# First version of a hand-synchronised adaLN block: ALiBi attention, top-1 experts and one shared PSUM side bank, scheduled in (g, k) places across five engines

A Trainium2 kernel in raw Bass, reviewed for correctness before it was run.

## The reference

~~~python
import numpy as np
import jax
import jax.numpy as jnp
def _softmax(x, axis=-1):
    return jax.nn.softmax(x, axis=axis)
def _gelu(x):
    return jax.nn.gelu(x, approximate=True)
def _silu(x):
    return jax.nn.silu(x)
def _sigmoid(x):
    return jax.nn.sigmoid(x)
def _layernorm(x, axis=-1, eps=1e-05):
    m = jnp.mean(x, axis=axis, keepdims=True)
    v = jnp.var(x, axis=axis, keepdims=True)
    return (x - m) / jnp.sqrt(v + eps)
def _scatter_add(tgt, idx, src, axis=0):
    return tgt.at[idx].add(src)
def _segment_sum(src, seg, n):
    return jax.ops.segment_sum(src, seg, n)
kernel_name = 'mk_adaln_d1_jaxref_r8_5af3c6'
def setup_inputs(seed: int=0):
    np.random.seed(seed)
    _w = jnp.asarray
    def _L0_attn_setup():
        import jax, jax.numpy as jnp
        import numpy as np
        B, T, D_MODEL, N_HEADS = (2, 256, 128, 16)
        key = jax.random.key(seed)
        ks = jax.random.split(key, 5)
        w_scale = 0.02
        return {'x': jax.random.normal(ks[0], (B, T, D_MODEL), jnp.float32), 'Wq': jax.random.normal(ks[1], (D_MODEL, D_MODEL), jnp.float32) * w_scale, 'Wk': jax.random.normal(ks[2], (D_MODEL, D_MODEL), jnp.float32) * w_scale, 'Wv': jax.random.normal(ks[3], (D_MODEL, D_MODEL), jnp.float32) * w_scale, 'Wo': jax.random.normal(ks[4], (D_MODEL, D_MODEL), jnp.float32) * w_scale}
    _L0_attn_in = _L0_attn_setup()
    def _L0_ffn_setup():
        import jax, jax.numpy as jnp
        import numpy as np
        B, S, H, E = (2, 1024, 128, 8)
        SCALE = 0.5
        key = jax.random.key(seed)
        k1, k2 = jax.random.split(key)
        x = jax.random.normal(k1, (B, S, H), dtype=jnp.float32)
        gate_w = jax.random.normal(k2, (E, H), dtype=jnp.float32) * 0.02
        coeff = SCALE * (1.0 + 0.05 * jnp.arange(E, dtype=jnp.float32))
        expert_w = coeff[:, None, None] * jnp.eye(H, dtype=jnp.float32)
        return {'x': x, 'gate_w': gate_w, 'expert_w': expert_w}
    _L0_ffn_in = _L0_ffn_setup()
    _L0_c = _w((lambda *s: np.random.randn(*s).astype(np.float32) * 0.05)(4, 128))
    _L0_wmod = _w((lambda *s: np.random.randn(*s).astype(np.float32) * 0.05)(128, 6 * 128) * 128 ** (-0.5))
    _d = {'L0_attn_x': _L0_attn_in['x'], 'L0_attn_Wq': _L0_attn_in['Wq'], 'L0_attn_Wk': _L0_attn_in['Wk'], 'L0_attn_Wv': _L0_attn_in['Wv'], 'L0_attn_Wo': _L0_attn_in['Wo'], 'L0_ffn_gate_w': _L0_ffn_in['gate_w'], 'L0_ffn_expert_w': _L0_ffn_in['expert_w'], 'L0_c': _L0_c, 'L0_wmod': _L0_wmod}
    _x0 = _d['L0_attn_x']
    _d['L0_attn_x'] = jax.random.normal(jax.random.fold_in(jax.random.key(seed), 1), (4, 512, 128), dtype=_x0.dtype)
    del _x0
    return _d
def reference(L0_attn_x, L0_attn_Wq, L0_attn_Wk, L0_attn_Wv, L0_attn_Wo, L0_ffn_gate_w, L0_ffn_expert_w, L0_c, L0_wmod):
    def _L0_attn_ref(x, Wq, Wk, Wv, Wo):
        import jax, jax.numpy as jnp
        import numpy as np
        B, T, D_MODEL, N_HEADS = (2, 256, 128, 16)
        Bv, Tv, _ = x.shape
        H = N_HEADS
        D = D_MODEL // H
        q = (x @ Wq.T).reshape(Bv, Tv, H, D).transpose(0, 2, 1, 3)
        k = (x @ Wk.T).reshape(Bv, Tv, H, D).transpose(0, 2, 1, 3)
        v = (x @ Wv.T).reshape(Bv, Tv, H, D).transpose(0, 2, 1, 3)
        scale = jnp.sqrt(jnp.asarray(D, jnp.float32))
        scores = jnp.einsum('bhqd,bhkd->bhqk', q, k) / scale
        slopes = jnp.asarray([2.0 ** (-8.0 * h / H) for h in range(1, H + 1)], jnp.float32)
        pos = jnp.arange(Tv)
        dist = jnp.abs(pos[None, :] - pos[:, None]).astype(jnp.float32)
        bias = -dist[None, :, :] * slopes[:, None, None]
        causal_mask = jnp.triu(jnp.ones((Tv, Tv), dtype=bool), 1)
        bias = jnp.where(causal_mask[None, :, :], -jnp.inf, bias)
        scores = scores + bias[None]
        attn = jax.nn.softmax(scores, axis=-1)
        out = jnp.einsum('bhqk,bhkd->bhqd', attn, v)
        out = out.transpose(0, 2, 1, 3).reshape(Bv, Tv, D_MODEL)
        return out @ Wo.T
    def _L0_ffn_ref(x, gate_w, expert_w):
        import jax, jax.numpy as jnp
        import numpy as np
        B, S, H, E = (2, 1024, 128, 8)
        SCALE = 0.5
        scores = jnp.einsum('bsh,eh->bse', x, gate_w)
        chosen = jnp.argmax(scores, axis=-1)
        onehot = jax.nn.one_hot(chosen, gate_w.shape[0], dtype=x.dtype)
        expert_out = jnp.einsum('bsh,efh->bsef', x, expert_w)
        return x + jnp.einsum('bsef,bse->bsf', expert_out, onehot)
    x = L0_attn_x
    mod = (_silu(L0_c) @ L0_wmod).reshape(L0_c.shape[0], 6, 1, -1)
    sa, ca, ga, sb, cb, gb = (mod[:, 0], mod[:, 1], mod[:, 2], mod[:, 3], mod[:, 4], mod[:, 5])
    ga = (2 * (ga >= 0) - 1) * jnp.maximum(jnp.abs(ga), 0.25)
    gb = (2 * (gb >= 0) - 1) * jnp.maximum(jnp.abs(gb), 0.25)
    h = _layernorm(x, axis=-1) * (1 + ca) + sa
    x = x + ga * _L0_attn_ref(h, L0_attn_Wq, L0_attn_Wk, L0_attn_Wv, L0_attn_Wo)
    h = _layernorm(x, axis=-1) * (1 + cb) + sb
    x = x + gb * _L0_ffn_ref(h, L0_ffn_gate_w, L0_ffn_expert_w)
    return x
_drawn_inputs = setup_inputs
def setup_inputs(seed=0):
    import zlib
    import numpy as np
    out = dict(_drawn_inputs(seed))
    spreads = {}
    factors = {'L0_attn_Wq': 8.0,
     'L0_attn_Wk': 8.0,
     'L0_attn_Wv': 8.0,
     'L0_attn_Wo': 8.0,
     'L0_ffn_gate_w': 4.057}
    for name, (base, spread) in spreads.items():
        noise = np.random.default_rng([zlib.crc32(name.encode()), seed]).standard_normal(out[name].shape)
        drawn = base * np.exp(spread * noise) if base else spread * noise
        out[name] = jnp.asarray(drawn.astype(out[name].dtype))
    for name, factor in factors.items():
        out[name] = (out[name] * factor).astype(out[name].dtype)
    return out
~~~

## The kernel

A first version; none has passed the check yet.

The kernel computes the whole block for four batches in one pass. Attention scores come from stacked bf16 split products that carry the ALiBi and mask rows. Pass A finds row maxima, pass B recomputes shifted scores for the exponentials, and a packed matmul forms values and row sums. All remaining transposes and the query, key, value, output and gate projections share one PSUM bank, `side`, in a fixed order of uses, spread over the places of the main loop so that neighbouring batches overlap.

~~~python
import concourse.bass as bass
from concourse import mybir
from contextlib import ExitStack
def adaln_block(nc, x, wqT, wkT, wvT, woT, gwT, ewT, cT, wmod, qrows, krows, ident, identb, causal,
                choose, order, out):
    f32, bf16, i32 = mybir.dt.float32, mybir.dt.bfloat16, mybir.dt.int32
    ALU, ACT, AX = mybir.AluOpType, mybir.ActivationFunctionType, mybir.AxisListType
    B, T, D = x.shape
    H = 16
    DH = D // H
    E = gwT.shape[1]
    TT = T // 128
    PAIRS = H // 2
    QUADS = H // 4
    NP = B * PAIRS
    EPS = 1e-5
    R_BIAS, R_PROD, R_MAX, R_MASK = 0, 6, 54, 56
    R_END = 63
    QPART = [0, 0, 0, 1, 1, 2]
    KPART = [0, 1, 2, 0, 1, 0]
    LAG = 3
    AB, BB = 3, 2
    PW = 1280
    BSTEP = [[(t, t, 128, 128 * t) for t in range(TT)],
             [(0, 1, 384, 0), (2, 3, 128, 384)],
             [(1, 2, 256, 0)]]
    ASTEP = [[(3, 512, 0)], [(2, 384, 0), (0, 128, 384)], [(1, 256, 0)]]
    WIDTH = [512, 512, 256]
    P_AT = [0, 512, 1024]
    SIDE = {(0, 2): [("gate_onehot", 2)],
            (1, 0): [("mask0", 2)], (1, 1): [("mask1", 2)], (1, 2): [("mask2", 2)],
            (2, 0): [("mask3", 2)], (2, 2): [("mask4", 2), ("norm1", -1)],
            (3, 0): [("mask5", 2)], (3, 1): [("mask6", 2)], (3, 2): [("mask7", 2), ("query", -1)],
            (4, 1): [("key", -1)], (4, 2): [("attn", 1)],
            (5, 0): [("outproj", 1)], (5, 1): [("expert_back", 2)], (5, 2): [("attn_back", 1)],
            (6, 2): [("norm2", 1)], (7, 0): [("value", -1)], (7, 1): [("gate", 1)]}
    LAST = 8 * (B + 1) + 5 + 1
    def tasks(g, k):
        found = []
        if g < 0:
            return [(name, 0) for name in ("norm1", "query", "key", "value")] if k == 0 else []
        if g % 2 == 0 and k == 0 and 0 <= g // 2 - 3 < NP // 2:
            found.append(("heads_back", g // 2 - 3))
        if g % 2 == 0 and k == 1 and 0 <= g // 2 - 1 < NP // 2:
            found.append(("maxima", g // 2 - 1))
        for name, ahead in SIDE.get((g % 8, k), []):
            b = g // 8 - ahead
            if 0 <= b < B and not (ahead == -1 and b == 0):
                found.append((name, b))
        return found
    PLACES = [(-1, 0)] + [(g, k) for g in range(LAST) for k in range(3)]
    BY_DVE = {"heads_back", "attn_back", "gate", "expert_back"} | {f"mask{e}" for e in range(E)}
    USES = [t for p in PLACES for t in tasks(*p)]
    USE = {t: n for n, t in enumerate(USES)}
    def emptied(n):
        dve = sum(name in BY_DVE for name, _ in USES[:n])
        return dve, n - dve
    def by_dve(name, n):
        return emptied(USE[name, n] + 1)[0]
    def by_act(name, n):
        return emptied(USE[name, n] + 1)[1]
    NORMS = [("norm1", 0)]
    for g in range(LAST):
        for k in range(3):
            if g % 8 == 0 and k == 1 and g // 8 + 1 < B:
                NORMS.append(("norm1", g // 8 + 1))
            NORMS += [("norm2", b) for name, b in tasks(g, k) if name == "attn_back"]
    ctx = ExitStack()
    with ctx:
        def sb(name, shape, dt=f32):
            return ctx.enter_context(nc.sbuf_tensor(name, shape, dt))
        def pb(name):
            return ctx.enter_context(nc.psum_tensor(name, [128, 512], f32))
        def sem(name):
            return ctx.enter_context(nc.semaphore(name))
        wq_sb, wk_sb, wv_sb, wo_sb = (sb(n, [D, D]) for n in ("wq_sb", "wk_sb", "wv_sb", "wo_sb"))
        gw_sb = sb("gw_sb", [D, E])
        ew_in = sb("ew_in", [D, E, D])
        ew_sb = sb("ew_sb", [D, E, D])
        wmod_sb = sb("wmod_sb", [D, 6 * D])
        ident_sb = sb("ident_sb", [128, 128])
        identb_sb = sb("identb_sb", [128, 128], bf16)
        causal_sb = sb("causal_sb", [128, 512])
        choose_sb = sb("choose_sb", [E, E, 128], bf16)
        order_sb = sb("order_sb", [128, E])
        c_sb, c_exp, c_silu = sb("c_sb", [D, B]), sb("c_exp", [D, B]), sb("c_silu", [D, B])
        mod_sb = sb("mod_sb", [D, 6, B])
        gates = sb("gates", [D, 2, B])
        gate_sign, gate_size = sb("gate_sign", [D, 2, B]), sb("gate_size", [D, 2, B])
        x_sb = sb("x_sb", [128, B, TT, D])
        stats = sb("stats", [128, TT, 6])
        meanvar = sb("meanvar", [128, TT, 2])
        var_eps = sb("var_eps", [128, TT])
        half_bits = sb("half_bits", [128, TT], i32)
        rstd = sb("rstd", [128, TT])
        newton = sb("newton", [128, TT])
        normed = sb("normed", [128, TT, D])
        hT = sb("hT", [D, T])
        proj = sb("proj", [128, 2, T])
        rest = sb("rest", [128, 2, T])
        parts = sb("parts", [128, 2, 3, T], bf16)
        q_stack = [sb(f"q_stack{i}", [128, PAIRS * T], bf16) for i in range(2)]
        k_stack = [sb(f"k_stack{i}", [128, PAIRS * T], bf16) for i in range(2)]
        v_aug = sb("v_aug", [128, 2, TT, H, 32])
        junk = sb("junk", [128, 512], bf16)
        maxima = sb("maxima", [128, 2, TT, 4])
        neg_max = sb("neg_max", [128, 2, TT, 4, 2], bf16)
        maxT = sb("maxT", [8, 2, T], bf16)
        probs = sb("probs", [128, 2, 4, PW])
        headsT = sb("headsT", [128, T])
        inv_sum = sb("inv_sum", [128, TT, 4])
        attn = sb("attn", [128, TT, D])
        attnT = sb("attnT", [D, T])
        backT = sb("backT", [D, 2, T])
        x1 = sb("x1", [128, 2, TT, D])
        h2T = sb("h2T", [D, T])
        top = sb("top", [128, TT])
        is_top = sb("is_top", [128, TT, E])
        rank = sb("rank", [128, TT, E])
        onehot = sb("onehot", [128, TT, E], bf16)
        onehotT = sb("onehotT", [E, T], bf16)
        masked = sb("masked", [D, 2, T])
        result = sb("result", [128, TT, D])
        scratch = nc.dram_tensor("parts_scratch", [B, 2, 3, 128, T], bf16).ap()
        a_bank = [pb(f"a_bank{i}") for i in range(AB)]
        b_bank = [pb(f"b_bank{i}") for i in range(BB)]
        v_bank = pb("v_bank")
        e_bank = pb("e_bank")
        side = pb("side")
        loaded_x = sem("loaded_x")
        loaded_c = sem("loaded_c")
        loaded_w = sem("loaded_w")
        loaded_rows = sem("loaded_rows")
        v_cleared = sem("v_cleared")
        experts_ready = sem("experts_ready")
        silu_exp = sem("silu_exp")
        silu_done = sem("silu_done")
        mod_summed = sem("mod_summed")
        mod_copied = sem("mod_copied")
        mod_ready = sem("mod_ready")
        rsqrt_begun = sem("rsqrt_begun")
        norm_done = sem("norm_done")
        side_filled = sem("side_filled")
        side_by_dve = sem("side_by_dve")
        side_by_act = sem("side_by_act")
        parts_done = sem("parts_done")
        parts_stored = [sem(f"parts_stored{i}") for i in range(2)]
        stacked = [sem(f"stacked{i}") for i in range(2)]
        a_filled = sem("a_filled")
        a_emptied = sem("a_emptied")
        b_filled = sem("b_filled")
        b_emptied = sem("b_emptied")
        maxima_split = sem("maxima_split")
        max_rows = [sem(f"max_rows{i}") for i in range(2)]
        zeroed = sem("zeroed")
        v_filled = sem("v_filled")
        v_emptied = sem("v_emptied")
        onehot_ready = sem("onehot_ready")
        experts_fed = sem("experts_fed")
        e_emptied = sem("e_emptied")
        stored = sem("stored")
        dve_step = sem("dve_step")
        pool_step = sem("pool_step")
        LOADED_W = 16 * 13
        block = ctx.enter_context(nc.Block())
        @block.sync
        def _(sp):
            sp.dma_start(c_sb[:, :], cT).then_inc(loaded_c, 16)
            for t in range(TT):
                sp.dma_start(x_sb[:, 0, t, :], x[0, 128 * t:128 * t + 128, :]).then_inc(loaded_x, 16)
            for dst, src in ((wmod_sb[:, :], wmod), (ident_sb[:, :], ident), (wq_sb[:, :], wqT),
                             (wk_sb[:, :], wkT), (wv_sb[:, :], wvT), (causal_sb[:, :], causal),
                             (identb_sb[:, :], identb), (ew_in[:, :, :], ewT), (wo_sb[:, :], woT),
                             (gw_sb[:, :], gwT), (choose_sb[:, :, :], choose), (order_sb[:, :], order)):
                sp.dma_start(dst, src).then_inc(loaded_w, 16)
            for i in range(2):
                for par in range(2):
                    at = 64 * par
                    sp.dma_start(q_stack[i][at:at + R_PROD, :], qrows[par, 0:R_PROD, :]).then_inc(loaded_rows, 16)
                    sp.dma_start(k_stack[i][at:at + R_PROD, :], krows[par, 0:R_PROD, :]).then_inc(loaded_rows, 16)
                    sp.dma_start(k_stack[i][at + R_MAX:at + R_END, :], krows[par, R_PROD:, :]).then_inc(loaded_rows, 16)
                    sp.dma_start(q_stack[i][at + R_MASK:at + R_END, :], qrows[par, R_PROD:, :]).then_inc(loaded_rows, 16)
                if i == 0:
                    sp.dma_start(x_sb[:, 1:B, :, :], x[1:B].rearrange("b (t p) d -> p b t d", p=128)).then_inc(loaded_w, 16)
            def stack(b):
                for s, st in ((0, q_stack[b % 2]), (1, k_stack[b % 2])):
                    sp.wait_ge(parts_done, 2 * b + s + 1)
                    for n in range(3):
                        sp.dma_start(scratch[b, s, n], parts[:, s, n, :]).then_inc(parts_stored[s], 16)
                    if b >= 2 and s == 0:
                        sp.wait_ge(b_filled, 3 * PAIRS * 2 * (b - 1))
                    sp.wait_ge(parts_stored[s], 48 * (b + 1))
                    for n, part in enumerate(KPART if s else QPART):
                        for par in range(2):
                            at = 64 * par + R_PROD + DH * n
                            src = scratch[b, s, part, 64 * par:64 * par + 64, :]
                            sp.dma_start(st[at:at + DH, :], src.rearrange("(d j) t -> d (j t)", d=DH))\
                              .then_inc(stacked[b % 2], 16)
            for g, k in PLACES:
                for name, n in tasks(g, k):
                    if name == "maxima":
                        sp.wait_ge(side_by_act, by_act(name, n))
                        for c in range(4):
                            pair = (4 * n + c) // 2 % PAIRS
                            at = 64 * (c % 2) + R_MAX
                            dst = q_stack[n // QUADS % 2][at:at + 2, pair * T:(pair + 1) * T]
                            sp.dma_start(dst, maxT[2 * c:2 * c + 2, n % 2, :]).then_inc(max_rows[n % 2], 16)
                    if name == "key":
                        stack(n)
                    if name == "expert_back":
                        sp.wait_ge(side_by_dve, by_dve(name, n))
                        sp.dma_start(out[n].rearrange("(t p) d -> p t d", p=128), result[:, :, :]).then_inc(stored, 16)
            sp.wait_ge(stored, 16 * B)
        @block.gpsimd
        def _(pool):
            steps = [0]
            def link(ins):
                steps[0] += 1
                ins.then_inc(pool_step, 1)
                pool.wait_ge(pool_step, steps[0])
            def norm(n, src):
                pool.wait_ge(rsqrt_begun, n + 1)
                for _ in range(3):
                    link(nc.gpsimd.tensor_tensor(newton[:, :], rstd[:, :], rstd[:, :], ALU.mult))
                    link(nc.gpsimd.tensor_tensor(newton[:, :], newton[:, :], var_eps[:, :], ALU.mult))
                    link(nc.gpsimd.tensor_scalar(newton[:, :], newton[:, :], -0.5, 1.5, ALU.mult, ALU.add))
                    link(nc.gpsimd.tensor_tensor(rstd[:, :], rstd[:, :], newton[:, :], ALU.mult))
                if n >= 1:
                    pool.wait_ge(side_filled, USE[NORMS[n - 1]] + 1)
                for t in range(TT):
                    last = nc.gpsimd.tensor_scalar(normed[:, t, :], src[:, t, :], meanvar[:, t, 0:1],
                                                   rstd[:, t:t + 1], ALU.subtract, ALU.mult)
                last.then_inc(norm_done, 1)
            def split(s, b):
                pool.wait_ge(side_by_act, by_act("key" if s else "query", b))
                if b >= 1:
                    pool.wait_ge(parts_stored[s], 48 * b)
                part = parts[:, s, :, :]
                link(nc.gpsimd.tensor_scalar(part[:, 0, :], proj[:, s, :], 1.0, None, ALU.mult))
                link(nc.gpsimd.tensor_tensor(rest[:, s, :], proj[:, s, :], part[:, 0, :], ALU.subtract))
                link(nc.gpsimd.tensor_scalar(part[:, 1, :], rest[:, s, :], 1.0, None, ALU.mult))
                nc.gpsimd.tensor_tensor(part[:, 2, :], rest[:, s, :], part[:, 1, :], ALU.subtract)\
                    .then_inc(parts_done, 1)
            nc.gpsimd.memset(v_aug[:, :, :, :, :], 0.0).then_inc(v_cleared, 1)
            pool.wait_ge(v_cleared, 1)
            nc.gpsimd.memset(v_aug[:, :, :, :, DH:DH + 1], 1.0).then_inc(v_cleared, 1)
            norms = 0
            norm(norms, x_sb[:, 0, :, :])
            norms += 1
            split(0, 0)
            split(1, 0)
            pool.wait_ge(loaded_w, LOADED_W)
            nc.gpsimd.tensor_tensor(ew_sb[:, :, :], ew_in[:, :, :],
                                    ident_sb[:, :].unsqueeze(1).broadcast_to([128, E, 128]), ALU.add)\
                .then_inc(experts_ready, 1)
            for g in range(LAST):
                for k in range(3):
                    if k == 0 and 0 <= g - LAG < NP:
                        pair = g - LAG
                        for par in range(2):
                            pool.wait_ge(b_emptied, 6 * pair + par + 1)
                            diag = probs[:, pair // 2 % 2, 2 * (pair % 2) + par, 0:512]\
                                .rearrange("p (t q) -> p t q", t=TT)
                            nc.gpsimd.affine_select(out=diag, in_=diag, compare_op=ALU.is_ge, fill=0.0, base=0,
                                                    pattern=[[0, TT], [1, 128]], channel_multiplier=-1)\
                                .then_inc(zeroed, 1)
                    if g % 8 == 0 and k == 1 and g // 8 + 1 < B:
                        norm(norms, x_sb[:, g // 8 + 1, :, :])
                        norms += 1
                    for name, b in tasks(g, k):
                        if name == "query":
                            split(0, b)
                        if name == "key":
                            split(1, b)
                        if name == "attn_back":
                            norm(norms, x1[:, b % 2, :, :])
                            norms += 1
        @block.tensor
        def _(pe):
            def fill(task):
                dve, act = emptied(USE[task])
                if dve:
                    pe.wait_ge(side_by_dve, dve)
                if act:
                    pe.wait_ge(side_by_act, act)
            def turned(dst, src, idn, n=TT):
                for t in range(n):
                    last = nc.tensor.transpose(dst[:, 128 * t:128 * t + 128], src(t), idn)
                return last
            def feed_expert(e, b):
                pe.wait_ge(side_by_dve, by_dve(f"mask{e}", b))
                if e == 0:
                    pe.wait_ge(experts_ready, 1)
                    if b >= 1:
                        pe.wait_ge(e_emptied, b)
                nc.tensor.matmul(e_bank[:, :], ew_sb[:, e, :], masked[:, e % 2, :], start=(e == 0),
                                 stop=(e == E - 1)).then_inc(experts_fed, 1)
            def task(name, n):
                if name.startswith("mask"):
                    e = int(name[4:])
                    if e >= 1:
                        feed_expert(e - 1, n)
                fill((name, n))
                if name == "norm1" or name == "norm2":
                    pe.wait_ge(norm_done, NORMS.index((name, n)) + 1)
                    last = turned(side, lambda t: normed[:, t, :], ident_sb[:, :])
                if name in ("query", "key", "value"):
                    pe.wait_ge(side_by_act, by_act("norm1", n))
                if name == "query":
                    last = nc.tensor.matmul(side[:, :], wq_sb[:, :], hT[:, :], start=True, stop=True)
                if name == "key":
                    last = nc.tensor.matmul(side[:, :], wk_sb[:, :], hT[:, :], start=True, stop=True)
                if name == "value":
                    for t in range(TT):
                        last = nc.tensor.matmul(side[:, 128 * t:128 * t + 128], hT[:, 128 * t:128 * t + 128],
                                                wv_sb[:, :], start=True, stop=True)
                if name == "maxima":
                    pe.wait_ge(maxima_split, n + 1)
                    last = turned(side[0:8, 0:256].bitcast(bf16),
                                  lambda t: neg_max[:, n % 2, t, :, :].rearrange("p c s -> p (c s)"), identb_sb[:, :])
                if name == "heads_back":
                    pe.wait_ge(v_emptied, n + 1)
                    last = turned(side, lambda t: headsT[:, 128 * t:128 * t + 128], ident_sb[:, :])
                if name == "attn":
                    pe.wait_ge(side_by_dve, by_dve("heads_back", QUADS * n + QUADS - 1))
                    last = turned(side, lambda t: attn[:, t, :], ident_sb[:, :])
                if name == "outproj":
                    pe.wait_ge(side_by_act, by_act("attn", n))
                    last = nc.tensor.matmul(side[:, :], wo_sb[:, :], attnT[:, :], start=True, stop=True)
                if name == "attn_back":
                    pe.wait_ge(side_by_act, by_act("outproj", n))
                    last = turned(side, lambda t: backT[:, 0, 128 * t:128 * t + 128], ident_sb[:, :])
                if name == "gate":
                    pe.wait_ge(side_by_act, by_act("norm2", n))
                    for t in range(TT):
                        last = nc.tensor.matmul(side[:, E * t:E * t + E], h2T[:, 128 * t:128 * t + 128],
                                                gw_sb[:, :], start=True, stop=True)
                if name == "gate_onehot":
                    pe.wait_ge(onehot_ready, n + 1)
                    last = turned(side[0:E, 0:256].bitcast(bf16), lambda t: onehot[:, t, :], identb_sb[:, :])
                if name.startswith("mask"):
                    pe.wait_ge(side_by_act, by_act("gate_onehot", n))
                    last = nc.tensor.matmul(side[:, :], choose_sb[:, e, :], onehotT[:, :], start=True, stop=True)
                if name == "expert_back":
                    pe.wait_ge(e_emptied, n + 1)
                    last = turned(side, lambda t: backT[:, 1, 128 * t:128 * t + 128], ident_sb[:, :])
                last.then_inc(side_filled, 1)
            def pass_a(g, k):
                b, pair = divmod(g, PAIRS)
                if pair == 0 and k == 0:
                    pe.wait_ge(stacked[b % 2], 16 * 24 * (b // 2 + 1))
                    pe.wait_ge(loaded_rows, 16 * 16)
                for par in range(2):
                    n = 6 * g + 2 * k + par
                    if n >= AB:
                        pe.wait_ge(a_emptied, n - AB + 1)
                    rows = slice(64 * par, 64 * par + R_MAX)
                    for t, keys, at in ASTEP[k]:
                        q0 = pair * T + 128 * t
                        last = nc.tensor.matmul(a_bank[n % AB][:, at:at + keys], q_stack[b % 2][rows, q0:q0 + 128],
                                                k_stack[b % 2][rows, pair * T:pair * T + keys], start=True, stop=True)
                    last.then_inc(a_filled, 1)
            def pass_b(g, k):
                b, pair = divmod(g, PAIRS)
                if k == 0 and g % 2 == 0:
                    pe.wait_ge(max_rows[g // 2 % 2], 64 * (g // 4 + 1))
                for par in range(2):
                    n = 6 * g + 2 * k + par
                    if n >= BB:
                        pe.wait_ge(b_emptied, n - BB + 1)
                    rows = slice(64 * par, 64 * par + (R_END if k == 0 else R_MASK))
                    for kt, qt, cols, at in BSTEP[k]:
                        q0, k0 = pair * T + 128 * qt, pair * T + 128 * kt
                        last = nc.tensor.matmul(b_bank[n % BB][:, at:at + cols], k_stack[b % 2][rows, k0:k0 + 128],
                                                q_stack[b % 2][rows, q0:q0 + cols], start=True, stop=True)
                    last.then_inc(b_filled, 1)
            def values(u):
                b, quad = divmod(u, QUADS)
                pe.wait_ge(b_emptied, 12 * (u + 1))
                pe.wait_ge(zeroed, 4 * (u + 1))
                pe.wait_ge(side_by_act, by_act("value", b))
                if u >= 1:
                    pe.wait_ge(v_emptied, u)
                for s in range(3):
                    for kt, qt, cols, at in BSTEP[s]:
                        for c in range(4):
                            last = nc.tensor.matmul(v_bank[32 * c:32 * c + 32, 128 * qt:128 * qt + cols],
                                                    v_aug[:, b % 2, kt, 4 * quad + c, :],
                                                    probs[:, u % 2, c, P_AT[s] + at:P_AT[s] + at + cols],
                                                    start=(s == 0 and kt == 0), stop=(s == 2),
                                                    tile_position=(0, 32 * c))
                last.then_inc(v_filled, 1)
            pe.wait_ge(loaded_w, LOADED_W)
            pe.wait_ge(silu_done, 1)
            for j in range(6):
                last = nc.tensor.matmul(e_bank[:, B * j:B * j + B], wmod_sb[:, D * j:D * j + D], c_silu[:, :],
                                        start=True, stop=True)
            last.then_inc(mod_summed, 1)
            for g, k in PLACES:
                for name, n in tasks(g, k):
                    task(name, n)
                    if name == f"mask{E - 1}":
                        feed_expert(E - 1, n)
                if 0 <= g < NP:
                    pass_a(g, k)
                if k == 1 and g % 2 == 1 and 0 <= (g - 5) // 2 < NP // 2:
                    values((g - 5) // 2)
                if 0 <= g - LAG < NP:
                    pass_b(g - LAG, k)
        @block.scalar
        def _(act):
            def task(name, n):
                if name in BY_DVE:
                    return
                act.wait_ge(side_filled, USE[name, n] + 1)
                if name == "norm1":
                    if n == 0:
                        act.wait_ge(mod_ready, 1)
                    ins = nc.scalar.activation(hT[:, :], side[:, :], ACT.Identity, bias=mod_sb[:, 0, n:n + 1],
                                               scale=mod_sb[:, 1, n:n + 1])
                if name in ("query", "key"):
                    s = int(name == "key")
                    if n >= 1:
                        act.wait_ge(parts_done, 2 * (n - 1) + s + 1)
                    ins = nc.scalar.activation(proj[:, s, :], side[:, :], ACT.Copy,
                                               scale=1.0 if s else float(DH) ** -0.5)
                if name == "value":
                    act.wait_ge(v_cleared, 2)
                    if n >= 2:
                        act.wait_ge(v_filled, QUADS * (n - 1))
                    ins = nc.scalar.activation(v_aug[:, n % 2, :, :, 0:DH],
                                               side[:, :].rearrange("p (t h d) -> p t h d", t=TT, h=H), ACT.Copy)
                if name == "maxima":
                    if n >= 2:
                        act.wait_ge(max_rows[n % 2], 64 * (n // 2))
                    ins = nc.scalar.activation(maxT[:, n % 2, :], side[0:8, 0:256].bitcast(bf16), ACT.Copy)
                if name == "attn":
                    ins = nc.scalar.activation(attnT[:, :], side[:, :], ACT.Copy)
                if name == "outproj":
                    ins = nc.scalar.activation(backT[:, 0, :], side[:, :], ACT.Copy, scale=gates[:, 0, n:n + 1])
                if name == "norm2":
                    if n >= 1:
                        act.wait_ge(side_by_dve, by_dve(f"mask{E - 1}", n - 1))
                    ins = nc.scalar.activation(h2T[:, :], side[:, :], ACT.Identity, bias=mod_sb[:, 3, n:n + 1],
                                               scale=mod_sb[:, 4, n:n + 1])
                if name == "gate_onehot":
                    ins = nc.scalar.activation(onehotT[:, :], side[0:E, 0:256].bitcast(bf16), ACT.Copy)
                ins.then_inc(side_by_act, 1)
            def exps(g, k):
                u = g // 2
                for par in range(2):
                    n = 6 * g + 2 * k + par
                    act.wait_ge(b_filled, n + 1)
                    if u >= 2 and g % 2 == 0 and k == 0 and par == 0:
                        act.wait_ge(v_filled, u - 1)
                    nc.scalar.activation(probs[:, u % 2, 2 * (g % 2) + par, P_AT[k]:P_AT[k] + WIDTH[k]],
                                         b_bank[n % BB][:, 0:WIDTH[k]], ACT.Exp).then_inc(b_emptied, 1)
            act.wait_ge(loaded_c, 16)
            nc.scalar.activation(c_exp[:, :], c_sb[:, :], ACT.Exp, scale=-1.0).then_inc(silu_exp, 1)
            act.wait_ge(mod_summed, 1)
            nc.scalar.activation(mod_sb[:, :, :], e_bank[:, 0:6 * B].rearrange("p (j b) -> p j b", j=6), ACT.Copy)\
                .then_inc(mod_copied, 1)
            for g, k in PLACES:
                if 0 <= g - LAG < NP:
                    exps(g - LAG, k)
                if k == 1 and g % 2 == 1 and 0 <= (g - 5) // 2 < NP // 2:
                    u = (g - 5) // 2
                    act.wait_ge(v_filled, u + 1)
                    if u >= 1:
                        act.wait_ge(side_by_dve, by_dve("heads_back", u - 1))
                    nc.scalar.activation(headsT[:, :], v_bank[:, :], ACT.Copy).then_inc(v_emptied, 1)
                for name, n in tasks(g, k):
                    task(name, n)
                if (g % 8, k) == (4, 0) and 0 <= g // 8 - 2 < B:
                    b = g // 8 - 2
                    act.wait_ge(experts_fed, E * (b + 1))
                    nc.scalar.activation(backT[:, 1, :], e_bank[:, :], ACT.Copy, scale=gates[:, 1, b:b + 1])\
                        .then_inc(e_emptied, 1)
        @block.vector
        def _(dve):
            steps = [0]
            def link(ins):
                steps[0] += 1
                ins.then_inc(dve_step, 1)
                dve.wait_ge(dve_step, steps[0])
            def begin_norm(n, src):
                if n >= 1:
                    dve.wait_ge(norm_done, n)
                for t in range(TT):
                    last = nc.vector.bn_stats(stats[:, t, :], src[:, t, :])
                link(last)
                for t in range(TT):
                    last = nc.vector.bn_aggr(meanvar[:, t, :], stats[:, t, :])
                link(last)
                link(nc.vector.tensor_scalar(var_eps[:, :], meanvar[:, :, 1], EPS, None, ALU.add))
                link(nc.vector.tensor_scalar(half_bits[:, :], var_eps[:, :].bitcast(i32), 1, None,
                                             ALU.logical_shift_right))
                nc.vector.tensor_scalar(rstd[:, :].bitcast(i32), half_bits[:, :], -1.0, float(0x5F3759DF),
                                        ALU.mult, ALU.add).then_inc(rsqrt_begun, 1)
            def task(name, n):
                if name not in BY_DVE:
                    return
                dve.wait_ge(side_filled, USE[name, n] + 1)
                if name == "heads_back":
                    b, quad = divmod(n, QUADS)
                    if quad == 0 and b >= 1:
                        dve.wait_ge(side_by_act, by_act("attn", b - 1))
                    got = side[:, :].rearrange("p (t c w) -> p t c w", t=TT, c=4)
                    link(nc.vector.reciprocal(inv_sum[:, :, :], got[:, :, :, DH]))
                    dst = attn[:, :, 32 * quad:32 * quad + 32].rearrange("p t (c d) -> p t c d", c=4)
                    nc.vector.tensor_tensor(dst, got[:, :, :, 0:DH],
                                            inv_sum[:, :, :].unsqueeze(3).broadcast_to([128, TT, 4, DH]),
                                            ALU.mult).then_inc(side_by_dve, 1)
                if name == "attn_back":
                    nc.vector.tensor_tensor(x1[:, n % 2, :, :], side[:, :].rearrange("p (t d) -> p t d", t=TT),
                                            x_sb[:, n, :, :], ALU.add).then_inc(side_by_dve, 1)
                if name == "gate":
                    got = side[:, 0:TT * E].rearrange("p (t e) -> p t e", t=TT)
                    link(nc.vector.reduce_max(top[:, :], got, AX.X))
                    nc.vector.tensor_tensor(is_top[:, :, :], got, top[:, :].unsqueeze(2).broadcast_to([128, TT, E]),
                                            ALU.is_equal).then_inc(side_by_dve, 1)
                    dve.wait_ge(side_by_dve, by_dve(name, n))
                    link(nc.vector.tensor_tensor(rank[:, :, :], is_top[:, :, :],
                                                 order_sb[:, :].unsqueeze(1).broadcast_to([128, TT, E]), ALU.mult))
                    link(nc.vector.reduce_max(top[:, :], rank[:, :, :], AX.X))
                    nc.vector.tensor_tensor(onehot[:, :, :], rank[:, :, :],
                                            top[:, :].unsqueeze(2).broadcast_to([128, TT, E]), ALU.is_equal)\
                        .then_inc(onehot_ready, 1)
                if name.startswith("mask"):
                    e = int(name[4:])
                    if E * n + e >= 2:
                        dve.wait_ge(experts_fed, E * n + e - 1)
                    nc.vector.tensor_tensor(masked[:, e % 2, :], side[:, :], h2T[:, :], ALU.mult)\
                        .then_inc(side_by_dve, 1)
                if name == "expert_back":
                    if n >= 1:
                        dve.wait_ge(stored, 16 * n)
                    nc.vector.tensor_tensor(result[:, :, :], side[:, :].rearrange("p (t d) -> p t d", t=TT),
                                            x1[:, n % 2, :, :], ALU.add).then_inc(side_by_dve, 1)
            def pass_a_max(g, k):
                u = g // 2
                for par in range(2):
                    n = 6 * g + 2 * k + par
                    c = 2 * (g % 2) + par
                    dve.wait_ge(a_filled, n + 1)
                    for t, keys, at in ASTEP[k]:
                        last = nc.vector.tensor_tensor_reduce(
                            out=junk[:, 0:keys], in0=a_bank[n % AB][:, at:at + keys], in1=causal_sb[:, T - keys:T],
                            scale=1.0, scalar=-3.0e38, op0=ALU.add, op1=ALU.max,
                            accum_out=maxima[:, u % 2, t, c:c + 1])
                    last.then_inc(a_emptied, 1)
                if g % 2 == 1 and k == 2:
                    dve.wait_ge(a_emptied, 6 * (g + 1))
                    if u >= 2:
                        dve.wait_ge(side_filled, USE["maxima", u - 2] + 1)
                    hi, lo = neg_max[:, u % 2, :, :, 0], neg_max[:, u % 2, :, :, 1]
                    link(nc.vector.tensor_scalar(hi, maxima[:, u % 2, :, :], -1.0, None, ALU.mult))
                    nc.vector.scalar_tensor_tensor(out=lo, in0=maxima[:, u % 2, :, :], scalar=-1.0, in1=hi,
                                                   op0=ALU.mult, op1=ALU.subtract).then_inc(maxima_split, 1)
            dve.wait_ge(loaded_x, 16 * TT)
            begin_norm(0, x_sb[:, 0, :, :])
            dve.wait_ge(silu_exp, 1)
            link(nc.vector.tensor_scalar(c_exp[:, :], c_exp[:, :], 1.0, None, ALU.add))
            link(nc.vector.reciprocal(c_exp[:, :], c_exp[:, :]))
            nc.vector.tensor_tensor(c_silu[:, :], c_exp[:, :], c_sb[:, :], ALU.mult).then_inc(silu_done, 1)
            dve.wait_ge(mod_copied, 1)
            for i in range(2):
                nc.vector.tensor_scalar(gate_sign[:, i, :], mod_sb[:, 3 * i + 2, :], 0.0, 2.0, ALU.is_ge, ALU.mult)
                link(nc.vector.tensor_scalar(gate_size[:, i, :], mod_sb[:, 3 * i + 2, :], -1.0, None, ALU.mult))
                link(nc.vector.tensor_tensor(gate_size[:, i, :], gate_size[:, i, :], mod_sb[:, 3 * i + 2, :], ALU.max))
                link(nc.vector.tensor_scalar(gate_size[:, i, :], gate_size[:, i, :], 0.25, None, ALU.max))
                link(nc.vector.scalar_tensor_tensor(out=gates[:, i, :], in0=gate_sign[:, i, :], scalar=-1.0,
                                                    in1=gate_size[:, i, :], op0=ALU.add, op1=ALU.mult))
                last = nc.vector.tensor_scalar(mod_sb[:, 3 * i + 1, :], mod_sb[:, 3 * i + 1, :], 1.0, None, ALU.add)
            last.then_inc(mod_ready, 1)
            dve.wait_ge(loaded_w, LOADED_W)
            norms = 1
            for g, k in PLACES:
                if 0 <= g < NP:
                    pass_a_max(g, k)
                for name, n in tasks(g, k):
                    task(name, n)
                    if name == "attn_back":
                        dve.wait_ge(side_by_dve, by_dve(name, n))
                        begin_norm(norms, x1[:, n % 2, :, :])
                        norms += 1
                if g >= 0 and g % 8 == 0 and k == 0 and g // 8 + 1 < B:
                    begin_norm(norms, x_sb[:, g // 8 + 1, :, :])
                    norms += 1
def constants(B=4, T=512, H=16, E=8):
    import ml_dtypes
    import numpy as np
    bf = ml_dtypes.bfloat16
    PAIRS = H // 2
    pos = (np.arange(T) - T // 2).astype(bf)
    block = np.arange(T) % 128 // 16
    qrows = np.zeros((2, 13, PAIRS, T), bf)
    krows = np.zeros((2, 15, PAIRS, T), bf)
    for par in range(2):
        for pair in range(PAIRS):
            left = np.float32(2.0 ** (-8.0 * (2 * pair + par + 1) / H))
            for n in range(3):
                part = bf(left)
                left = np.float32(left - np.float32(part))
                qrows[par, 2 * n, pair] = part
                qrows[par, 2 * n + 1, pair] = pos
                krows[par, 2 * n, pair] = pos
                krows[par, 2 * n + 1, pair] = -part
    krows[:, 6:8] = 1.0
    for s in range(1, 8):
        qrows[:, 5 + s, :, :] = (block < s).astype(bf)
        krows[:, 7 + s, :, :] = np.where(block == s, -16384.0, 0.0).astype(bf)
    causal = np.zeros((128, T), np.float32)
    causal[:, T - 128:] = np.where(np.arange(128)[None, :] > np.arange(128)[:, None], -1e30, 0.0)
    choose = np.zeros((E, E, 128), bf)
    for e in range(E):
        choose[e, e, :] = 1.0
    return {"qrows": qrows.reshape(2, 13, -1), "krows": krows.reshape(2, 15, -1),
            "ident": np.eye(128, dtype=np.float32), "identb": np.eye(128).astype(bf), "causal": causal,
            "choose": choose, "order": np.tile(np.arange(E, 0, -1, dtype=np.float32), (128, 1))}
def kernel(L0_attn_x, L0_attn_Wq, L0_attn_Wk, L0_attn_Wv, L0_attn_Wo, L0_ffn_gate_w, L0_ffn_expert_w, L0_c, L0_wmod):
    import numpy as np
    import concourse.bacc as bacc
    from concourse import mybir as mb
    from concourse.bass_utils import run_bass_kernel_spmd
    feature = np.array([(2 * pair + par) * 8 + d for par in range(2) for d in range(8) for pair in range(8)])
    arrays = {
        "x": L0_attn_x,
        "wqT": L0_attn_Wq[feature].T,
        "wkT": L0_attn_Wk[feature].T,
        "wvT": L0_attn_Wv.T,
        "woT": L0_attn_Wo.T,
        "gwT": L0_ffn_gate_w.T,
        "ewT": L0_ffn_expert_w.transpose(2, 0, 1),
        "cT": L0_c.T,
        "wmod": L0_wmod,
    }
    arrays = {k: np.ascontiguousarray(v) for k, v in {**arrays, **constants()}.items()}
    nc = bacc.Bacc("TRN2", target_bir_lowering=False, num_devices=1)
    args = [nc.dram_tensor(k, a.shape, mb.dt.from_np(a.dtype), kind="ExternalInput").ap() for k, a in arrays.items()]
    out = nc.dram_tensor("out", L0_attn_x.shape, mb.dt.float32, kind="ExternalOutput").ap()
    adaln_block(nc, *args, out)
    r = run_bass_kernel_spmd(nc, [arrays], core_ids=[0])
    return r.results[0]["out"]
~~~

## The check

The check is the build for the chip, then a run in the instruction-level simulator with its race detector on. The run must end, and the outputs must be finite and agree with the reference within bounds. The ways it can end:

A. it passes
B. a data race: two accesses to the same memory (SBUF, PSUM or DRAM) that nothing orders, a PSUM bank conflict among them
C. a semaphore race: a wait that different increments can meet, or an increment or clear that is not ordered with a wait and can change what the wait sees
D. deadlock or hang: instructions wait on each other for ever, whether the build finds the cycle, the simulator stops, or the run times out
E. NaN or inf turns up in an output or on the way
F. wrong values: finite, but they differ from the reference by more than the check allows
G. a read of memory that was never written or still holds another tile's data, or an access out of bounds
H. the build refuses the kernel: no space, an operand or instruction that the hardware rules do not allow, or a check of the builder such as low-precision accumulation
I. the chip stops the program with an error

## The review, before the run

**Space.** The eight `pb` tensors fill the eight PSUM banks. SBUF comes to roughly 162 KiB per partition, below the usable limit. About 40 semaphores are used.

**Loads.** `loaded_w` receives 13 increments of 16 (12 listed, plus the rest of `x`) and is waited on only at 208. `loaded_rows` receives 16 DMAs and is waited on at 256. `loaded_x` is waited on at 64. No partial count is used.

**Reused DMA semaphores.** `stacked` gets 24 DMAs per batch, and batch b+2 is held by `sp.wait_ge(b_filled, 3 * PAIRS * 2 * (b - 1))`. `max_rows` gets 64 per quad, and ScalarE refuses to refill `maxT` before that count. `parts_stored` gets 48 per batch and guards both the read-back and the overwrite of `parts`. All are safe.

**Same-engine read-after-write.** The `link` chains cover the norm, split and gate arithmetic. `dve.wait_ge(a_emptied, 6 * (g + 1))` covers `maxima`. Back-to-back writes of `junk` rely on VectorE order alone.

**PSUM banks.** `a_bank`, `b_bank` and `side` each have a filled count and an emptied count. Within one place, different parities land in different banks.

**Uninitialised reads.** Pass A stops at row 54. Pass B reads to row 56 or 63, all loaded. `v_aug` is cleared before its ones are written.

**Numerics.** The bit-trick seed is rounded in fp32, but three Newton steps absorb that. The three-part bf16 products keep scores close to fp32.

**Least trusted: order within one place.** For each (g, k), TensorE runs every task of `tasks(g, k)`, then `pass_a`, `values`, and last `pass_b(g - LAG, k)`. ScalarE runs `exps(g - LAG, k)` first and its tasks afterwards. VectorE runs `pass_a_max(g, k)` first and its tasks afterwards.

A place with one `side` task other than `mask7` is harmless, because that task needs only earlier places to have emptied the bank. A place with two tasks is different. The second `fill` needs the first task emptied within the same place. The emptying engine is first blocked on matmuls that TensorE issues after that `fill`.

The first two-task place in the main loop is (4, 1). There `tasks` returns `maxima` 1 (4 // 2 - 1) and `key` 1 (`(4, 1): [("key", -1)]`). The uses of `side` up to there are norm1 0, query 0, key 0, value 0, maxima 0, norm1 1, query 1, maxima 1, key 1. All are emptied by ScalarE.

- TensorE fills `side` with `maxima` 1. Then `fill(("key", 1))` executes `pe.wait_ge(side_by_act, 8)`. Seven increments exist, and the eighth is the copy of `maxima` 1 into `maxT`.
- ScalarE at (4, 1) first enters `exps(1, 1)`, where n = 8, and executes `act.wait_ge(b_filled, 9)`. Pair 0 gave 6 increments and `pass_b(1, 0)` gave 2, so the count is 8. The ninth comes from `pass_b(1, 1)`, which stands after the blocked `fill`.

Each engine waits for the other. The Trainium skill's page "PSUM — Partial Sum Buffer" says ScalarE's queue is strict FIFO and matmuls run in program order, so nothing can slip past. The preamble place (-1, 0) also holds four tasks, but no `exps` runs there, so it passes.

The same shape returns on VectorE at (18, 0). `heads_back` 6 is followed by `mask3` 0, while VectorE sits in `pass_a_max(18, 0)` waiting for `a_filled` 109, with 108 given. `mask4` + `norm1` at (18, 2) and `mask7` + `query` at (19, 2) repeat it.

Nothing before (4, 1) showed a race or an unwritten read. The remaining doubt is a builder refusal, for example of `ACT.Copy` with a pointer scale or of `tile_position` at column 96.

A 2%, B 3%, C 1%, D 86%, E 1%, F 1%, G 1%, H 5%, I 0%.

Forecast: D

## The result

The version failed with a data race.

~~~text
RaceCondition: Single-core race (core 0)
WRITE(junk) without proper synchronization with prior op WRITE(junk) which is DVE instruction #27, but this WRITE is only synchronized with DVE instructions through #26.
Prior Instruction I-3701 : DVE TENSOR_TENSOR_REDUCE_ADD_MAX wait:S[a_filled]>=1 out=[dt.bfloat16@junk_set:[[512, 128], [1, 512]], dt.float32@maxima_set+12:[[32, 128], [1, 1]]] in=[dt.float32@a_bank0_set:[[512, 128], [1, 512]], dt.float32@causal_sb_set:[[512, 128], [1, 512]], -300000000000000000000000000000000000000, 1] isa_opcode=174 verify=True op_name=TENSOR_TENSOR_REDUCE_ADD_MAX rd1_en=True subdim=0 shape=CustomDveShape.TTSS imm2=0.0 row=1 perf_max=0 stateful=False 
Current Instruction I-3703 : DVE TENSOR_TENSOR_REDUCE_ADD_MAX wait:S[a_filled]>=2 out=[dt.bfloat16@junk_set:[[512, 128], [1, 512]], dt.float32@maxima_set+13:[[32, 128], [1, 1]]] in=[dt.float32@a_bank1_set:[[512, 128], [1, 512]], dt.float32@causal_sb_set:[[512, 128], [1, 512]], -300000000000000000000000000000000000000, 1] isa_opcode=174 verify=True op_name=TENSOR_TENSOR_REDUCE_ADD_MAX rd1_en=True subdim=0 shape=CustomDveShape.TTSS imm2=0.0 row=1 perf_max=0 stateful=False 
~~~

## The repair

A later version passed the same check. Against the failing version:

~~~diff
--- before.py
+++ after.py
@@ -102,7 +102,7 @@
         q_stack = [sb(f"q_stack{i}", [128, PAIRS * T], bf16) for i in range(2)]
         k_stack = [sb(f"k_stack{i}", [128, PAIRS * T], bf16) for i in range(2)]
         v_aug = sb("v_aug", [128, 2, TT, H, 32])
-        junk = sb("junk", [128, 512], bf16)
+        scored = sb("scored", [128, 4, 512], bf16)
         maxima = sb("maxima", [128, 2, TT, 4])
         neg_max = sb("neg_max", [128, 2, TT, 4, 2], bf16)
         maxT = sb("maxT", [8, 2, T], bf16)
@@ -397,16 +397,20 @@
                                         start=True, stop=True)
             last.then_inc(mod_summed, 1)
             for g, k in PLACES:
-                for name, n in tasks(g, k):
-                    task(name, n)
-                    if name == f"mask{E - 1}":
-                        feed_expert(E - 1, n)
+                here = tasks(g, k)
+                if here:
+                    task(*here[0])
                 if 0 <= g < NP:
                     pass_a(g, k)
                 if k == 1 and g % 2 == 1 and 0 <= (g - 5) // 2 < NP // 2:
                     values((g - 5) // 2)
                 if 0 <= g - LAG < NP:
                     pass_b(g - LAG, k)
+                for name, n in here[1:]:
+                    task(name, n)
+                for name, n in here:
+                    if name == f"mask{E - 1}":
+                        feed_expert(E - 1, n)
         @block.scalar
         def _(act):
             def task(name, n):
@@ -542,10 +546,12 @@
                 for par in range(2):
                     n = 6 * g + 2 * k + par
                     c = 2 * (g % 2) + par
+                    if n >= 4:
+                        dve.wait_ge(a_emptied, n - 3)
                     dve.wait_ge(a_filled, n + 1)
                     for t, keys, at in ASTEP[k]:
                         last = nc.vector.tensor_tensor_reduce(
-                            out=junk[:, 0:keys], in0=a_bank[n % AB][:, at:at + keys], in1=causal_sb[:, T - keys:T],
+                            out=scored[:, n % 4, at:at + keys], in0=a_bank[n % AB][:, at:at + keys], in1=causal_sb[:, T - keys:T],
                             scale=1.0, scalar=-3.0e38, op0=ALU.add, op1=ALU.max,
                             accum_out=maxima[:, u % 2, t, c:c + 1])
                     last.then_inc(a_emptied, 1)
~~~

## Which parts matter

Each of these was run through the same check:

- only the part of the repair at lines 400 to 403 (from `for name, n in tasks(g, k):`) of the failing version: deadlocked ("DeadlockException: Deadlock detected! / simulate(): machine quiescent with 31 timeline(s) still parked — deadlock: /   core 0 I-3019: parked on SemWait { wait: SyncWait { sync_type: semaphore, id: 113, ant_name: Some("side_filled"), wait_mode: sem_ge_imm, wait_value: Some(2), wait_reg: None }, receive_overhead_ns: 8 }")
- only the part of the repair at lines 545 to 545 (from `dve.wait_ge(a_filled, n + 1)`) of the failing version: failed with a data race, as before
- the repair without its part at lines 410 to 410 (from `@block.scalar`) of the failing version: deadlocked ("DeadlockException: Deadlock detected! / simulate(): machine quiescent with 31 timeline(s) still parked — deadlock: /   core 0 I-3019: parked on SemWait { wait: SyncWait { sync_type: semaphore, id: 113, ant_name: Some("side_filled"), wait_mode: sem_ge_imm, wait_value: Some(2), wait_reg: None }, receive_overhead_ns: 8 }")
- the repair without its part at lines 545 to 545 (from `dve.wait_ge(a_filled, n + 1)`) of the failing version: passed the check

## Why

**The fault.** `junk = sb("junk", [128, 512], bf16)` is one discard buffer for the elementwise output of every pass-A reduction. Each call writes it from column 0: `out=junk[:, 0:keys]`. Between the write of step n = 0 and that of step n = 1, VectorE has no wait that covers the earlier one. `dve.wait_ge(a_filled, n + 1)` waits on TensorE.

**The message.** The prior instruction reads `a_bank0` and writes `maxima_set+12`. `maxima` is laid out `[2, TT, 4]`, so offset 12 is t = 3, c = 0: g = 0, k = 0, par 0, n = 0. The current one reads `a_bank1`, writes offset 13 and waits for `a_filled` >= 2: par 1, n = 1. Both write `junk[:, 0:512]`.

TensorE waits on VectorE's drain only from n = 3, through `if n >= AB:` and `pe.wait_ge(a_emptied, n - AB + 1)`. So `a_filled` >= 2 says nothing about reduction 0. The checker does not take VectorE program order as ordering two writes, and it stops there.

At k = 1 there is a second overlap inside one step: `ASTEP[1]` writes columns 0:384 and then 0:128, with no wait between.

**What removes it.** The change to `scored = sb("scored", [128, 4, 512], bf16)` and `out=scored[:, n % 4, at:at + keys]`. Four consecutive steps use four slots, and the two writes of a k = 1 step become disjoint (0:384 and 384:512).

Slot n % 4 was last written by step n - 4. Before filling for step n, TensorE waits for `a_emptied` >= n - 2, which means steps through n - 3 have finished. VectorE then waits for that fill, so the older writer is already ordered. This is a real ordering.

**The added wait.** `dve.wait_ge(a_emptied, n - 3)` is redundant for this check. The repair without it passed. Alone it left the race, as it must: it starts at n = 4, and the reported pair is n = 0 and 1. By the same count three slots would do (not run).

**The reordering of tasks.** The TensorE hunks have nothing to do with the race. They address the deadlock the review derived. At (4, 1) in the failing version, TensorE has `fill(("key", 1))` ahead of `pass_b(1, 1)`. ScalarE has `exps(1, 1)` ahead of its `maxima` 1 task. TensorE waits for `side_by_act` >= 8, ScalarE for `b_filled` >= 9, and each increment lies behind the other's wait. The counts hold by hand. No run shows it, because the race stops the failing version at g = 0.

**The two deadlocked runs.** They show a different thing: half of that edit. With `task(*here[0])` but no `here[1:]` loop, TensorE performs only `norm1` at place (-1, 0) and drops `query`, `key` and `value`. ScalarE, next in the same place, stands at `act.wait_ge(side_filled, USE[name, n] + 1)` with value 2 for `query` 0. Later `side` tasks would raise `side_filled`, but TensorE stands before them: it has gone on to `pass_a(0, 0)` and waits on `stacked`, which needs the dropped `query` and `key`.

In the run that kept `junk`, pass A therefore never started, which is why no race was reported.

**Not settled.** The buffer change alone was not run. By the counts above it would clear the race and then deadlock at (4, 1). One `junk` with a wait before every write was not run either.

## On a chip

The unordered writes should do no harm on a chip, because `junk` appears in the code only as an output and the values used go to separate `maxima` addresses. The Trainium skill's page "VectorE: DVE Perf Modes" measures stale same-engine reads after writes without a semaphore, but gives no case of two writes to a buffer nobody reads. The separate wait cycle at (4, 1) would, by the code, stop a chip too; that was not run.

## The review in hindsight

The review looked straight at the fault and passed over it: "Back-to-back writes of `junk` rely on VectorE order alone." It assumed that order on one engine is enough for two writes, and did not test this against the rest of the kernel. The code wraps dependent VectorE operations in `link`, and waits on `a_emptied` before reading `maxima`. Such waits stand before reads of earlier results, and would be pointless there if program order counted; that is a reason to ask whether it counts for two writes. Listing, for n = 0 and n = 1, every wait on VectorE and what it implies would have shown that nothing covers the first `junk` write.

The statement "Nothing before (4, 1) showed a race" followed from that omission. The pair races at g = 0, so the race had to be reported first.

The deadlock argument at (4, 1) is sound by its numbers: the use order of `side`, the value 8, and the value 9 against 8 given all check. The repair moves the second tasks behind `pass_b`, in line with it. It was a second fault behind the first, and 86% for D left only 3% for the letter that came.

## What to carry to other kernels

List every scratch output, including those nobody reads, and find the wait that orders each write after the previous overlapping write, even on one engine; the race detector here did not accept program order. Rotating slots can borrow an ordering that already exists: with three banks drained by `a_emptied`, four slots passed without any new wait. When one fault is found, keep looking at earlier trips, since the check reports the one the machine reaches first.
